# A change to a kernel

A Trainium2 kernel in raw Bass. Each change is traced through the code before it is run; then its result is given, and at the end why.

## The inputs

The reference program's inputs, by name, type and shape:

~~~text
x: float32 [4, 1024, 256]
cond_1024: float32 [4, 256]
ctx_1024: float32 [4, 77, 256]
L0_xcond_w_ada: float32 [256, 2304]
L0_xcond_b_ada: float32 [2304]
L0_xcond_w_qkv: float32 [256, 768]
L0_xcond_b_qkv: float32 [768]
L0_xcond_w_so: float32 [256, 256]
L0_xcond_b_so: float32 [256]
L0_xcond_w_q: float32 [256, 256]
L0_xcond_b_q: float32 [256]
L0_xcond_w_kv: float32 [256, 512]
L0_xcond_b_kv: float32 [512]
L0_xcond_w_co: float32 [256, 256]
L0_xcond_b_co: float32 [256]
L0_xcond_w_m1: float32 [256, 2048]
L0_xcond_b_m1: float32 [2048]
L0_xcond_w_m2: float32 [1024, 256]
L0_xcond_b_m2: float32 [256]
L1_xcond_ln_gamma: float32 [256]
L1_xcond_ln_beta: float32 [256]
L1_xcond_Wq: float32 [256, 256]
L1_xcond_Wk: float32 [256, 256]
L1_xcond_Wv: float32 [256, 256]
L1_xcond_router_W: float32 [768, 3]
L1_xcond_router_b: float32 [3]
L1_xcond_e_w1: float32 [3, 768, 512]
L1_xcond_e_b1: float32 [3, 512]
L1_xcond_e_w2: float32 [3, 512, 256]
L1_xcond_e_b2: float32 [3, 256]
L1_xcond_gate_w1: float32 [768, 256]
L1_xcond_gate_b1: float32 [256]
L1_xcond_gate_w2: float32 [256, 256]
L1_xcond_gate_b2: float32 [256]
L1_xcond_out_w: float32 [256, 256]
L1_xcond_out_b: float32 [256]
~~~

## The kernel

This version passes the check below. Parts that the changes do not touch are left out, as marked.

~~~python
from contextlib import ExitStack
import concourse.bass as bass
from concourse import mybir
F32 = mybir.dt.float32
BF16 = mybir.dt.bfloat16
ALU = mybir.AluOpType
ACT = mybir.ActivationFunctionType
AX = mybir.AxisListType
P = 128
NB, L, C = 4, 1024, 256
CB = C // P
WIN, SHIFT = 128, 64
TILES = 2
UT = TILES * WIN
UNITS = L // UT
H, D = 16, 16
SLOTS, PAIR, PAR = 4, 2, 2
HPS = PAIR * PAR
LC = 77
DV = D + 1
HID = 1024
HJ = HID // P
E = 3
RH = 2 * C
RB = RH // P
W1N = E * RH + C
W1B = W1N // P
EPS0, EPS1 = 1e-6, 1e-5
KNOCKED = -3.0e38
KNOCKED_BELOW = -2.9e38
_slots = ["s0", "p0", "s1", "p1"]
_cross = ["c0", "c1", "y0", "y1"]
BANK_JOBS = [
    ["q"] + [f"{x}{0}" for x in _slots] + ["o1"] + [f"{x}{0}" for x in _cross] + ["o2"],
# ... lines 35 to 43 stand in the diff
COLS = {}
_n = 0
for _name, _k in (("ada", 9 * CB), ("qkv", 3 * CB), ("q", CB), ("kv", 2 * CB), ("m1", 2 * HJ), ("gamma", CB),
                  ("beta", CB), ("e_b1", E * RB), ("gate_b1", CB), ("cond", NB * CB), ("e_b2", E * CB)):
    COLS[_name] = _n
    _n += _k
NCOL = _n
FIRST_ORDER = ["h00", "h01", "h10", "h11", "h20", "h21", "hg"]
TANH_ORDER = [f"m{j}" for j in range(HJ)] + FIRST_ORDER
TOPK_PER_UNIT = TILES * SLOTS * 4 * HPS
BIAS = ["so", "co", "mo", "e0", "e1", "e2", "g2"]
STEPS_A, STEPS_B = 2, 5
# ... lines 56 to 62 stand in the diff
    x_rows = x.rearrange("b l c -> (b l) c")
    out_rows = out.rearrange("b l c -> (b l) c")
    ctx_rows = ctx_in.rearrange("b l c -> (b l) c")
    with ExitStack() as stack:
        def sb(name, shape, dt=F32):
            return stack.enter_context(nc.sbuf_tensor(name, shape, dt))
        def sem(name):
            return stack.enter_context(nc.semaphore(name))
        Wqkv = sb("Wqkv", [P, CB, 3 * C])
        Wso = sb("Wso", [P, CB, C])
        Wso_g = sb("Wso_g", [P, CB, C])
        Wq2 = sb("Wq2", [P, CB, C])
        Wkv = sb("Wkv", [P, CB, 2 * C])
        Wco = sb("Wco", [P, CB, C])
        Wco_g = sb("Wco_g", [P, CB, C])
        Wm1 = sb("Wm1", [P, CB, 2 * HID])
# ... lines 79 to 107 left out
        vc = sb("vc", [LC, H, DV])
# ... lines 109 to 123 left out
        hA = sb("hA", [P, CB, UT])
        qT = sb("qT", [P, CB, UT])
        keys_or_knocked = sb("keys_or_knocked", [P, H * LC])
        km = keys_or_knocked[:, 0:PAR * CB * UT].rearrange("p (e f t) -> p e f t", e=PAR, f=CB)
        K = keys_or_knocked[:, 0:H * LC].rearrange("p (h c) -> p h c", h=H)
        va = sb("va", [P, TILES, H, DV])
        rmax = sb("rmax", [P, TILES, H])
        prob_or_scores = sb("prob_or_scores", [P, TILES * H * LC])
        prob = prob_or_scores[:, 0:H * P].rearrange("p (s i k) -> p s i k", s=SLOTS, i=HPS)
        S = prob_or_scores[:, :].rearrange("p (t h c) -> p t h c", t=TILES, h=H)
        probT = sb("probT", [P, SLOTS, HPS, P])
        rsum = sb("rsum", [P, TILES, H])
        on, oT, q2T = xnA, hA, qT
        on2 = prob_or_scores[:, 0:TILES * C].rearrange("p (t c) -> p t c", t=TILES)
        oT2 = km[:, 0]
        Dx = sb("Dx", [P, TILES, H, LC])
        M1 = sb("M1", [P, TILES, H, 8])
        M2 = sb("M2", [P, H, 8])
# ... lines 142 to 145 left out
        hE = gT[:, :, :].rearrange("p (a k) t -> p a k t", a=2)
# ... lines 147 to 176 left out
        psum = [stack.enter_context(nc.psum_tensor(f"bank{i}", [P, 512], F32)) for i in range(8)]
        full = [sem(f"full{i}") for i in range(8)]
        drained = [sem(f"drained{i}") for i in range(8)]
# ... lines 180 to 201 left out
        def wait_full(eng, name, u):
            bank, i, n = JOB[name]
            eng.wait_ge(full[bank], u * n + (i + 1))
        def wait_drained(eng, name, u):
            bank, i, n = JOB[name]
            eng.wait_ge(drained[bank], u * n + (i + 2))
        def wait_free(eng, name, u):
            bank, i, n = JOB[name]
            eng.wait_ge(drained[bank], u * n + (i + 1))
        def alone(eng):
            eng.sem_inc(passed, 1)
        def bank_of(name):
            return psum[JOB[name][0]]
# ... lines 215 to 227 left out
        def part_loads(dst, part):
            k = slice(part * CB, (part + 1) * CB)
            return [(dst[:, :, e * RH:(e + 1) * RH], ew1[e][:, k, :]) for e in range(E)] + \
                   [(dst[:, :, E * RH:W1N], gw1[:, k, :])]
# ... lines 232 to 235 left out
        rows_loads = [every_batch(ada[:, :, :].rearrange("b s c -> b (s c)"), b_ada)] + \
                     [every_batch(rows[:, i, :], v) for i, v in enumerate((b_so, b_co, b_m2))]
        wa_loads = [(Wso[:, :, :], blocks(w_so)), (Wco[:, :, :], blocks(w_co)), (Wqkv[:, :, :], blocks(w_qkv)),
                    (Wkv[:, :, :], blocks(w_kv)), (Wq2[:, :, :], blocks(w_q))]
        folded_loads = [every_batch(rrow[:, :], router_b), (out_row[:, :], rank1(out_b)), (rows[0:1, BIAS.index("g2"), :], rank1(gate_b2)),
# ... lines 241 to 250 left out
        def _(sp):
            for s in (*drained, mixed):
                sp.sem_inc(s, 1)
            sp.sem_inc(y_stored, 16)
# ... lines 255 to 288 left out
            sp.wait_ge(fold_read, FOLD_JOBS.index("anchor") + 1)
            for dst, src in evidence_loads:
                sp.dma_start(dst, src).then_inc(wb_loaded, 16)
            sp.wait_ge(fold_read, FOLD_JOBS.index("t01") + 1)
# ... lines 293 to 318 left out
        def _(pe):
            def prep_weights():
# ... lines 321 to 332 left out
                for n, w in enumerate((Wso, Wco)):
# ... lines 334 to 337 left out
                for n, sec in enumerate((1, 0, 4, 3, 7, 6)):
# ... lines 339 to 344 left out
            def fold_bank(name):
                n = FOLD_JOBS.index(name)
# ... lines 347 to 361 left out
            def fold_router():
# ... lines 363 to 368 left out
                pe.wait_ge(fold_read, FOLD_JOBS.index("r0") + 1)
# ... lines 370 to 388 left out
            def fold_qk():
                bk = fold_bank("MT")
                pe.wait_ge(fold_read, FOLD_JOBS.index("wq") + 1)
# ... lines 392 to 411 left out
            def fold_second(e):
                pe.wait_ge(fold_read, FOLD_JOBS.index(f"t{e}1") + 1)
# ... lines 414 to 459 left out
            def turn(name, src, u, sem_, per):
                wait_free(pe, name, u)
                pe.wait_ge(sem_, u * per + per)
                bk = bank_of(name)
# ... lines 464 to 466 left out
                m.then_inc(full[JOB[name][0]], 1)
            def feature_major(name, w, c0, src, u):
                wait_free(pe, name, u)
                bk = bank_of(name)
                for f in range(CB):
                    for k in range(CB):
                        m = pe.matmul(bk[:, f * UT:(f + 1) * UT], w[:, k, c0 + f * P:c0 + (f + 1) * P], src[:, k, :],
                                      start=(k == 0), stop=(k == CB - 1))
                m.then_inc(full[JOB[name][0]], 1)
            def bias_first(name, which):
                i = BIAS.index(which)
                lhsT = ones3 if i >= 3 else chooseB if which == "mo" else chooseA
                pe.matmul(bank_of(name)[:, :], lhsT[:, :], bias3[:, i:i + 1, :].to_broadcast([96, TILES, C]),
                          start=True, stop=False, skip_group_check=True)
            def token_major(name, src, w, nk, last=True):
                bk = bank_of(name)
                for k in range(nk):
                    for t in range(TILES):
                        m = pe.matmul(bk[:, t * C:(t + 1) * C], src[:, k, t * P:(t + 1) * P], w[:, k, :],
                                      start=False, stop=(k == nk - 1), skip_group_check=True)
# ... lines 487 to 504 stand in the diff
                    wait_drained(pe, "k", u)
                wait_free(pe, f"s{t}{s}", u)
                r, w = slice(32 * s, 32 * s + 32), slice(t * P, (t + 1) * P)
                for j in range(PAIR):
                    m = pe.matmul(psum[s][:, j * PAR * P:(j + 1) * PAR * P].rearrange("p (e k) -> p e k", e=PAR), qT[r, j, w], km[r, :, j, w],
                                  start=True, stop=True)
                m.then_inc(full[s], 1)
            def a_turn_probs(t, s, u):
                pe.wait_ge(probs, u * (TILES * SLOTS) + (t * SLOTS + s + 1))
                wait_free(pe, f"p{t}{s}", u)
                for i in range(HPS):
                    m = pe.transpose(psum[s][:, i * P:(i + 1) * P], prob[:, s, i, :], ident[:, :])
                m.then_inc(full[s], 1)
            def a_values(t, s, u):
                if s == 0:
# ... lines 520 to 523 left out
                for i in range(HPS):
                    h = head(s, i)
                    m = pe.matmul(psum[4][:, h * DV:(h + 1) * DV], probT[:, s, i, :], va[:, t, h, :], start=True, stop=True)
                if s == SLOTS - 1:
                    m.then_inc(full[4], 1)
            def a_turn_outputs(name, src, pv, u):
                wait_drained(pe, pv, u)
                wait_free(pe, name, u)
                bk = bank_of(name)
# ... lines 533 to 535 left out
                m.then_inc(full[JOB[name][0]], 1)
# ... lines 537 to 543 left out
            def a_query(u):
                wait_drained(pe, "ln2", u)
                feature_major("q2", Wq2, 0, hA, u)
            def a_cross_scores(t, s, u):
                if t == 0 and s == 0:
                    wait_drained(pe, "q2", u)
                wait_free(pe, f"c{t}{s}", u)
                r = slice(32 * s, 32 * s + 32)
                for j in range(PAIR):
                    m = pe.matmul(psum[s][:, j * PAR * LC:(j + 1) * PAR * LC].rearrange("p (e k) -> p e k", e=PAR),
                                  q2T[r, j, t * P:(t + 1) * P], kc[r, :, j, :], start=True, stop=True)
                m.then_inc(full[s], 1)
            def a_turn_picked(t, s, u):
# ... lines 557 to 561 left out
                m.then_inc(full[s], 1)
            def a_cross_values(t, s, u):
                if s == 0:
                    wait_free(pe, f"xv{t}", u)
                wait_drained(pe, f"y{t}{s}", u)
                for i in range(HPS):
                    h = head(s, i)
                    m = pe.matmul(psum[4][:, h * DV:(h + 1) * DV], probT[0:LC, s, i, :], vc[:, h, :], start=True, stop=True)
                if s == SLOTS - 1:
                    m.then_inc(full[4], 1)
            def b_hidden(j, u):
# ... lines 573 to 576 left out
                for half in range(2):
                    for k in range(CB):
                        c = half * HID + j * P
                        m = pe.matmul(bank_of(name)[:, half * UT:(half + 1) * UT], Wm1[:, k, c:c + P], hB[:, k, :],
                                      start=(k == 0), stop=(k == CB - 1))
                m.then_inc(full[JOB[name][0]], 1)
            def b_down(j, u):
# ... lines 584 to 590 left out
                if j == HJ - 1:
                    m.then_inc(full[7], 1)
            def b_turn_normed(u):
                turn("ln4", xnB, u, normed[3], TILES)
            def b_proto_scores(u):
                wait_drained(pe, "ln4", u)
# ... lines 597 to 601 left out
                m.then_inc(full[7], 1)
            def b_turn_weights(u):
                pe.wait_ge(proto_steps, u * 3 + 3)
                wait_free(pe, "wt", u)
                for t in range(TILES):
                    m = pe.transpose(bank_of("wt")[0:LC, t * P:(t + 1) * P], pw[:, t, :], ident[:, :])
                m.then_inc(full[JOB["wt"][0]], 1)
            def b_router(u):
# ... lines 610 to 613 left out
                m.then_inc(full[7], 1)
            def b_first_nx(name, c0, u):
                wait_free(pe, name, u)
                for n in range(2):
                    for k in range(CB):
                        pe.matmul(bank_of(name)[:, n * UT:(n + 1) * UT], W1nx[:, k, c0 + n * P:c0 + (n + 1) * P], nxT[:, k, :],
                                  start=(n == 0 and k == 0), stop=False, skip_group_check=True)
            def b_first_evidence(name, c0, u):
                for n in range(2):
                    m = pe.matmul(bank_of(name)[:, n * UT:(n + 1) * UT], Vp[:, c0 + n * P:c0 + (n + 1) * P], wT[:, :],
                                  start=False, stop=True, skip_group_check=True)
                m.then_inc(full[JOB[name][0]], 1)
            def b_first(name, c0, u):
                b_first_nx(name, c0, u)
                b_first_evidence(name, c0, u)
            def b_second(e, part, u):
                name = f"e{e}"
                if part == 0:
                    wait_free(pe, name, u)
                    bias_first(name, name)
                pe.wait_ge(gated, u * len(FIRST_ORDER) + (2 * e + part + 1))
                for k in (2 * part, 2 * part + 1):
                    for t in range(TILES):
                        m = pe.matmul(psum[7][:, t * C:(t + 1) * C], hE[:, e % 2, k, t * P:(t + 1) * P], W2p[:, e * RB + k, :],
                                      start=False, stop=(k == RB - 1), skip_group_check=True)
                if part == 1:
                    m.then_inc(full[7], 1)
            def b_gate(u):
                wait_free(pe, "g2", u)
                bias_first("g2", "g2")
                pe.wait_ge(gated, u * len(FIRST_ORDER) + len(FIRST_ORDER))
                token_major("g2", gs, Wg2, CB)
            def first_unit(u):
# ... lines 647 to 656 stand in the diff
                fold_gates(1)
                for s in range(SLOTS):
                    a_turn_probs(0, s, u)
                fold_gates(2)
                for s in range(SLOTS):
                    a_scores(1, s, u)
                fold_gates(3)
                pe.wait_ge(readA, 3)
                for s in range(SLOTS):
                    a_values(0, s, u)
                fold_mlp_gates(0)
                for s in range(SLOTS):
                    a_turn_probs(1, s, u)
                fold_mlp_gates(1)
                for s in range(SLOTS):
                    a_values(1, s, u)
                fold_router()
                a_turn_outputs("o1", on, "pv1", u)
# ... lines 675 to 682 left out
                for t in range(TILES):
                    for s in range(SLOTS):
                        a_cross_scores(t, s, u)
                fold_anchor()
                fold_turn_second(0)
                for s in range(SLOTS):
                    a_turn_picked(0, s, u)
                fold_second(0)
                for s in range(SLOTS):
                    a_cross_values(0, s, u)
                fold_turn_second(1)
                fold_second(1)
                fold_turn_second(2)
                for s in range(SLOTS):
                    a_turn_picked(1, s, u)
                fold_second(2)
                for s in range(SLOTS):
                    a_cross_values(1, s, u)
                a_turn_input(u + 1)
                a_turn_outputs("o2", on2, "xv1", u)
                a_project("o2", oT2, "co", Wco_g, u)
# ... lines 704 to 710 stand in the diff
                    wait_drained(pe, "xv1", ub)
                    alone(pe)
                    prep_b_context(first)
                if last is not None:
# ... lines 715 to 734 stand in the diff
                    pe.wait_ge(readA, last * 3 + 3)
                turn("ln3", xnB, ub, normed[2], TILES)
                a_turn_probs(0, 0, ua)
                b_hidden(0, ub)
                a_turn_probs(0, 1, ua)
                b_hidden(1, ub)
                a_turn_probs(0, 2, ua)
                a_turn_probs(0, 3, ua)
                a_scores(1, 0, ua)
                b_hidden(2, ub)
                a_scores(1, 1, ua)
                if first is not None:
                    pe.wait_ge(gatedB, first * HJ + HJ)
                b_down(0, ub)
                a_scores(1, 2, ua)
                a_scores(1, 3, ua)
# ... lines 751 to 765 left out
                a_values(1, 2, ua)
                a_values(1, 3, ua)
                b_down(3, ub)
                a_turn_outputs("o1", on, "pv1", ua)
                b_down(4, ub)
                if last is not None:
                    pe.wait_ge(gatedA, last * 4 + 4)
                a_project("o1", oT, "so", Wso_g, ua)
                b_hidden(6, ub)
                b_down(5, ub)
                b_hidden(7, ub)
                a_turn_query(ua)
                b_down(6, ub)
                a_query(ua)
                b_down(7, ub)
# ... lines 781 to 798 stand in the diff
                for s in range(SLOTS):
                    a_turn_picked(0, s, ua)
                b_first("h20", 2 * RH, ub)
                a_cross_values(0, 0, ua)
                a_cross_values(0, 1, ua)
                b_second(1, 0, ub)
                a_cross_values(0, 2, ua)
                a_cross_values(0, 3, ua)
                b_second(1, 1, ub)
                b_first("h21", 2 * RH + 2 * P, ub)
                b_first("hg", 3 * RH, ub)
# ... lines 810 to 820 stand in the diff
                a_project("o2", oT2, "co", Wco_g, ua)
            prep_weights()
            first_unit(0)
            with pe.Fori(0, NB) as b:
                both(b * UNITS + 1, b * UNITS, first=b)
                with pe.Fori(1, UNITS - 1) as r:
                    u = b * UNITS + r
                    both(u + 1, u)
                both(b * UNITS + UNITS, b * UNITS + (UNITS - 1), last=b + 1)
        @block.scalar
        def _(act):
            def copy_job(dst, name, u, view=None):
                wait_full(act, name, u)
                act.activation(dst, bank_of(name)[:, :] if view is None else view, ACT.Copy).then_inc(drained[JOB[name][0]], 1)
            def modulate(dst, name, u, scale, shift):
                wait_full(act, name, u)
                for f in range(CB):
                    i = act.activation(dst[:, f, :], bank_of(name)[:, f * UT:(f + 1) * UT], ACT.Identity,
                                       bias=shift(f), scale=scale(f))
                i.then_inc(drained[JOB[name][0]], 1)
            def add_bias(dst, name, u, c0):
                wait_full(act, name, u)
                for f in range(CB):
                    i = act.activation(dst[:, f, :], bank_of(name)[:, f * UT:(f + 1) * UT], ACT.Identity,
                                       bias=cols[:, c0 + f:c0 + f + 1])
                i.then_inc(drained[JOB[name][0]], 1)
            def a_modulate(name, u, first):
                modulate(hA, name, u, lambda f: modA[:, first + f:first + f + 1], lambda f: modA[:, first + CB + f:first + CB + f + 1])
            def a_keys(u):
                wait_full(act, "k", u)
                for e, m in enumerate((maskE, maskO)):
                    for f in range(CB):
# ... lines 853 to 858 stand in the diff
            def a_copy_turned(t, s, u, kind, np_=P):
                name = f"{kind}{t}{s}"
                wait_full(act, name, u)
                act.activation(probT[0:np_, s], psum[s][0:np_, :].rearrange("p (i q) -> p i q", i=HPS), ACT.Copy)\
                   .then_inc(drained[s], 1)
            def a_copy_outputs(name, dst, u):
                copy_job(dst[:, :, :].rearrange("p f t -> p (f t)"), name, u)
            def a_copy_scores(t, s, u):
                wait_full(act, f"c{t}{s}", u)
                act.activation(S[:, t, s * HPS:(s + 1) * HPS, :], psum[s][:, 0:HPS * LC].rearrange("p (i c) -> p i c", i=HPS),
                               ACT.Copy).then_inc(drained[s], 1)
            def a_cross_exp(t, half, u):
                act.wait_ge(shifted, u * (TILES * SLOTS) + (2 * (2 * t + half) + 2))
                g = slice(half * (H // 2), (half + 1) * (H // 2))
                act.activation(Dx[:, t, g], Dx[:, t, g], ACT.Exp, scale=float(D) ** -0.5).then_inc(cross_exp, 1)
            def b_tanh_mlp(j, u):
# ... lines 875 to 878 left out
                act.activation(tb[tb_of(name)][:, 0:UT], bank_of(name)[:, 0:UT], ACT.Tanh, bias=b1half[:, j:j + 1], scale=0.5)
                c = COLS["m1"] + j
                act.activation(gT[:, j, :], bank_of(name)[:, 0:UT], ACT.Identity, bias=cols[:, c:c + 1]).then_inc(tanh_done, 1)
            def b_tanh_first(name, dst, d0, n0, u):
                i = FIRST_ORDER.index(name)
                if i >= 2:
                    act.wait_ge(gated, u * len(FIRST_ORDER) + (i - 1))
                wait_full(act, name, u)
                for n in range(2):
                    act.activation(tb[tb_of(name)][:, n * UT:(n + 1) * UT], bank_of(name)[:, n * UT:(n + 1) * UT], ACT.Tanh,
                                   bias=betaH[:, n0 + n:n0 + n + 1], scale=0.5)
                for n in range(2):
                    o = dst[:, d0 + n, :]
                    if n == 0:
                        act.activation(o, bank_of(name)[:, 0:UT], ACT.Identity, bias=betaF[:, n0:n0 + 1]).then_inc(tanh_done, 1)
                    else:
                        act.activation(o, bank_of(name)[:, UT:2 * UT], ACT.Identity, bias=betaF[:, n0 + 1:n0 + 2])\
                           .then_inc(drained[JOB[name][0]], 1)
            def b_modulate(u):
                modulate(hB, "ln3", u, lambda f: modB[:, f:f + 1], lambda f: modB[:, CB + f:CB + f + 1])
            def b_affine(u):
                g, c = COLS["gamma"], COLS["beta"]
                modulate(nxT, "ln4", u, lambda f: cols[:, g + f:g + f + 1], lambda f: cols[:, c + f:c + f + 1])
            def b_proto_exp(u):
                wait_drained(act, "ps", u)
                act.activation(pw[:, :, :], pw[:, :, :], ACT.Exp, scale=float(C) ** -0.5).then_inc(proto_exp, 1)
            def b_copy_weights(u):
                wait_full(act, "wt", u)
                act.activation(wT[:, :], bank_of("wt")[0:LC, 0:UT], ACT.Copy).then_inc(drained[JOB["wt"][0]], 1)
            def b_route_exp(u):
                act.wait_ge(route_steps, u * 5 + 2)
                act.activation(rl[:, :, :], rl[:, :, :], ACT.Exp).then_inc(route_exp, 1)
            def b_gate_tanh(u):
                wait_full(act, "g2", u)
                act.activation(tg[:, :], psum[7][:, :], ACT.Tanh, scale=0.5).then_inc(drained[7], 1)
# ... lines 914 to 919 stand in the diff
                    a_copy_turned(0, s, u, "p")
                for s in range(SLOTS):
                    a_exp(1, s, u)
                for s in range(SLOTS):
                    a_copy_turned(1, s, u, "p")
                a_copy_outputs("o1", oT, u)
                a_modulate("ln2", u, 2 * CB)
                add_bias(q2T, "q2", u, COLS["q"])
                for t in range(TILES):
                    for s in range(SLOTS):
                        a_copy_scores(t, s, u)
                for t in range(TILES):
                    a_cross_exp(t, 0, u)
                    a_cross_exp(t, 1, u)
                    for s in range(SLOTS):
                        a_copy_turned(t, s, u, "y", LC)
                a_copy_outputs("o2", oT2, u)
            def both(ua, ub, first=None, last=None):
                if last is not None:
# ... lines 939 to 944 stand in the diff
                b_modulate(ub)
                a_exp(0, 1, ua)
                a_copy_turned(0, 0, ua, "p")
                a_exp(0, 2, ua)
                b_tanh_mlp(0, ub)
                a_exp(0, 3, ua)
                a_copy_turned(0, 1, ua, "p")
                b_tanh_mlp(1, ub)
                a_copy_turned(0, 2, ua, "p")
                a_copy_turned(0, 3, ua, "p")
                b_tanh_mlp(2, ub)
                for s in range(SLOTS):
                    a_exp(1, s, ua)
                b_tanh_mlp(3, ub)
                b_tanh_mlp(4, ub)
                a_copy_turned(1, 0, ua, "p")
                a_copy_turned(1, 1, ua, "p")
                b_tanh_mlp(5, ub)
                a_copy_turned(1, 2, ua, "p")
                a_copy_turned(1, 3, ua, "p")
                a_copy_outputs("o1", oT, ua)
                b_tanh_mlp(6, ub)
                b_tanh_mlp(7, ub)
                a_modulate("ln2", ua, 2 * CB)
                add_bias(q2T, "q2", ua, COLS["q"])
# ... lines 970 to 983 stand in the diff
                b_tanh_first("h10", hE[:, 1], 0, 4, ub)
                b_tanh_first("h11", hE[:, 1], 2, 6, ub)
                for s in range(SLOTS):
                    a_copy_turned(0, s, ua, "y", LC)
                b_tanh_first("h20", hE[:, 0], 0, 8, ub)
                a_cross_exp(1, 0, ua)
                b_tanh_first("h21", hE[:, 0], 2, 10, ub)
                a_cross_exp(1, 1, ua)
                b_tanh_first("hg", gs, 0, 12, ub)
                for s in range(SLOTS):
                    a_copy_turned(1, s, ua, "y", LC)
                a_copy_outputs("o2", oT2, ua)
                b_gate_tanh(ub)
            act.wait_ge(init_read, 1)
            act.activation(tanhT[:, :, :], cols[:, COLS["cond"]:COLS["cond"] + NB * CB].rearrange("p (b k) -> p k b", k=CB),
# ... lines 999 to 1009 left out
        def _(pool):
# ... lines 1011 to 1021 left out
            def gate_a(b):
                for n, (dst, w) in enumerate(((Wso_g, Wso), (Wco_g, Wco))):
# ... lines 1024 to 1057 left out
            pool.memset(va[:, :, :, :], 1.0).then_inc(consts, 1)
# ... lines 1059 to 1075 left out
        def _(dve):
# ... lines 1077 to 1096 left out
            def prep_weights():
                dve.wait_ge(consts, 9)
                for m, o in ((maskE, 0), (maskO, D)):
                    cv = ident[:, :].rearrange("p (s d) -> p s d", d=32)[:, :, o:o + D]
# ... lines 1101 to 1112 left out
                for n, col in enumerate((COLS["qkv"] + 2 * CB, COLS["kv"] + CB)):
                    chain(dve.tensor_copy(bv4[:, n], cols[:, col:col + CB].rearrange("p (k a) -> p k a", a=1).to_broadcast([P, CB, NB])))
                chain(dve.tensor_scalar(b1half[:, :], cols[:, COLS["m1"]:COLS["m1"] + HJ], 0.5, None, ALU.mult))
                for e, m in enumerate((maskE, maskO)):
# ... lines 1117 to 1125 left out
                def read_mods():
                    v = psum[7][:, 0:12 * NB].rearrange("p (n b) -> p b n", b=NB)
                    for n, one in enumerate((1.0, 0.0, 1.0, 0.0, 1.0, 0.0)):
# ... lines 1129 to 1139 left out
            def read_fold(name, *ops):
                n = FOLD_JOBS.index(name)
# ... lines 1142 to 1155 left out
            def fold_expert_biases():
                dve.wait_ge(folded_loaded, 16 * len(folded_loads))
                e0 = BIAS.index("e0")
# ... lines 1159 to 1161 left out
                dve.wait_ge(fold_read, FOLD_JOBS.index("b2") + 1)
# ... lines 1163 to 1194 left out
            def context_keys(b):
                dve.wait_ge(fullA, b * 3 + 2)
                alone(dve)
                for f in range(CB):
                    for e, m in enumerate((maskE, maskO)):
# ... lines 1200 to 1203 left out
            def context_values(b):
                dve.wait_ge(fullA, b * 3 + 3)
                alone(dve)
                dve.tensor_copy(vc[:, :, 0:D], psum[4][0:LC, 0:C].rearrange("p (h d) -> p h d", h=H)).then_inc(readA, 1)
# ... lines 1208 to 1219 left out
                dve.tensor_copy(GpR[:, :, 0:LC], psum[4][:, C:C + CB * LC].rearrange("p (k c) -> p k c", k=CB)).then_inc(readB, 1)
            def prep_b_evidence(b, k):
                dve.wait_ge(fullB, b * 5 + 2 + k)
                alone(dve)
                c0, c1 = k * 512, min((k + 1) * 512, W1N + E)
                dve.tensor_copy(Vp[:, c0:c1], psum[7 - k][0:LC, 0:c1 - c0]).then_inc(readB, 1)
            def ln_stats(i, src, u):
                for t in range(TILES):
                    dve.bn_stats(stat[i][:, t, :], src[:, t, :]).then_inc(stats[i], 1)
                dve.wait_ge(stats[i], u * 4 + 2)
                alone(dve)
                for t in range(TILES):
                    dve.bn_aggr(mv[i][:, t, :], stat[i][:, t, :]).then_inc(stats[i], 1)
            def ln_apply(i, src, dst, u):
                dve.wait_ge(rstds[i], u * 2 + 2)
                dve.wait_ge(stats[i], u * 4 + 4)
# ... lines 1236 to 1245 stand in the diff
                    c = COLS["qkv"] + f
                    i = dve.tensor_scalar(qT[:, f, :], bank_of("q")[:, f * UT:(f + 1) * UT], cols[:, c:c + 1], None, ALU.add)
                i.then_inc(drained[JOB["q"][0]], 1)
            def slot_scores(s):
                return psum[s][:, :].rearrange("p (i k) -> p i k", i=HPS)
            def a_max(t, s, u):
                wait_full(dve, f"s{t}{s}", u)
                dve.tensor_reduce(rmax[:, t, s * HPS:(s + 1) * HPS], slot_scores(s), AX.X, ALU.max).then_inc(row_max, 1)
            def a_subtract(t, s, u):
                dve.wait_ge(row_max, u * (TILES * SLOTS) + (t * SLOTS + s + 1))
                dve.tensor_tensor(prob[:, s], slot_scores(s), rmax[:, t, s * HPS:(s + 1) * HPS].rearrange("p (i a) -> p i a", a=1)
                                  .to_broadcast([P, HPS, P]), ALU.subtract).then_inc(drained[s], 1)
            def a_softmax(t, slots, u):
                for n, s in enumerate(slots):
                    a_max(t, s, u)
# ... lines 1261 to 1263 left out
            def a_normalise(n, name, dst, t, u):
                wait_full(dve, name, u)
                v = psum[4][:, 0:H * DV].rearrange("p (h d) -> p h d", h=H)
                dve.reciprocal(rsum[:, t, :], v[:, :, D]).then_inc(sums_inverted, 1)
                dve.wait_ge(sums_inverted, u * 4 + n + 1)
                dve.tensor_tensor(dst[:, t, :].rearrange("p (h d) -> p h d", h=H), v[:, :, 0:D],
                                  rsum[:, t, :].rearrange("p (h a) -> p h a", a=1).to_broadcast([P, H, D]), ALU.mult)\
                   .then_inc(drained[4], 1)
            def a_residual(dst, src, name, u):
                wait_full(dve, name, u)
                dve.tensor_tensor(dst[:, :, :].rearrange("p t c -> p (t c)"), src[:, :, :].rearrange("p t c -> p (t c)"),
                                  bank_of(name)[:, :], ALU.add).then_inc(drained[JOB[name][0]], 1)
# ... lines 1276 to 1293 left out
            def a_pick(t, half, u):
                dve.wait_ge(cross_exp, u * (TILES * 2) + (2 * t + half + 1))
                dve.wait_ge(topk, u * TOPK_PER_UNIT + topk_base(t, 2 * half + 1) + 4 * HPS)
                g = slice(half * (H // 2), (half + 1) * (H // 2))
                dve.scalar_tensor_tensor(Dx[:, t, g].rearrange("p h c -> p (h c)"), K[:, g, :].rearrange("p h c -> p (h c)"), KNOCKED_BELOW,
                                         Dx[:, t, g].rearrange("p h c -> p (h c)"), ALU.is_lt, ALU.mult).then_inc(picked, 1)
            def b_swiglu(j, u):
                name = f"m{j}"
                w = tb_of(name)
                dve.wait_ge(tanh_done, u * len(TANH_ORDER) + (TANH_ORDER.index(name) + 1))
# ... lines 1304 to 1306 left out
                dve.scalar_tensor_tensor(gT[:, j, :], bank_of(name)[:, UT:2 * UT], cols[:, c:c + 1], gT[:, j, :], ALU.add, ALU.mult)\
                   .then_inc(drained[JOB[name][0]], 1)
# ... lines 1309 to 1312 left out
            def b_proto_shift(u):
# ... lines 1314 to 1320 left out
                dve.tensor_tensor(pw[:, :, :], v, pm[:, :].rearrange("p (t a) -> p t a", a=1).to_broadcast([P, TILES, LC]),
                                  ALU.subtract).then_inc(drained[7], 1)
# ... lines 1323 to 1330 left out
            def b_route_shift(u):
# ... lines 1332 to 1334 left out
                dve.tensor_tensor(rl[:, :, :], v, rn[:, :, :], ALU.add)\
                   .then_inc(drained[7], 1)
# ... lines 1337 to 1349 left out
            def b_mix(e, u):
# ... lines 1351 to 1362 left out
                i.then_inc(drained[7], 1)
            def b_finish(u):
                wait_drained(dve, "g2", u)
                flat = lambda a: a[:, :, :].rearrange("p t c -> p (t c)")
                dve.scalar_tensor_tensor(flat(acc), tg[:, :], 1.0, flat(acc), ALU.add, ALU.mult).then_inc(mixed, 1)
                dve.wait_ge(mixed, u + 2)
                dve.tensor_tensor(flat(acc), flat(x2), flat(acc), ALU.add).then_inc(y_ready, 1)
            def a_load(u):
                dve.wait_ge(x_loaded, u * 48 + 48)
            def a_norm_input(u):
                a_load(u)
                ln_stats(0, xin, u)
            def first_unit(u):
                a_norm_input(u)
                ln_apply(0, xin, xnA, u)
# ... lines 1378 to 1384 stand in the diff
                fold_gates(2)
                a_softmax(1, range(SLOTS), u)
                fold_gates(3)
                a_normalise(0, "pv0", on, 0, u)
                fold_mlp_gates(0)
                fold_mlp_gates(1)
                prep_bias_rows()
                a_normalise(1, "pv1", on, 1, u)
                fold_router()
                fold_expert_biases()
                a_residual(x1, xin, "so", u)
                wait_drained(dve, "so", u)
                ln_stats(1, x1, u)
                fold_turn_qk()
                ln_apply(1, x1, xnA, u)
                fold_qk()
                three_parts(1, BIAS.index("e0"), len(BIAS))
                for s in range(SLOTS):
                    a_topk(0, s, u)
                a_pick(0, 0, u)
                a_topk(1, 0, u)
                a_pick(0, 1, u)
                fold_anchor()
                fold_turn_second(0)
                a_topk(1, 1, u)
                fold_second(0)
# ... lines 1411 to 1417 left out
                a_normalise(2, "xv0", on2, 0, u)
# ... lines 1419 to 1422 left out
                a_normalise(3, "xv1", on2, 1, u)
# ... lines 1424 to 1426 left out
            def both(ua, ub, first=None, last=None):
                if last is not None:
                    wait_drained(dve, "ln2", ub)
                    alone(dve)
                    prep_a(last)
                ln_stats(2, x2, ub)
                a_bias_queries(ua)
                if first is not None:
                    prep_b(first)
                    prep_b_context(first)
                if last is not None:
                    context_turned(last)
                ln_apply(2, x2, xnB, ub)
                if first is not None:
                    prep_b_evidence(first, 0)
# ... lines 1442 to 1448 stand in the diff
                if last is not None:
                    context_values(last)
                a_softmax(0, range(SLOTS), ua)
                b_swiglu(0, ub)
                b_swiglu(1, ub)
                a_softmax(1, (0, 1), ua)
                b_swiglu(2, ub)
                a_softmax(1, (2, 3), ua)
                b_swiglu(3, ub)
                b_swiglu(4, ub)
                a_normalise(0, "pv0", on, 0, ua)
                b_swiglu(5, ub)
                a_normalise(1, "pv1", on, 1, ua)
                a_residual(x1, xin, "so", ua)
                wait_drained(dve, "so", ua)
# ... lines 1464 to 1482 left out
                b_silu("h00", hE[:, 0], 0, ub)
                a_pick(0, 0, ua)
                b_silu("h01", hE[:, 0], 2, ub)
# ... lines 1486 to 1488 left out
                b_silu("h10", hE[:, 1], 0, ub)
                b_mix(0, ub)
                a_norm_input(ua + 1)
                b_silu("h11", hE[:, 1], 2, ub)
# ... lines 1493 to 1496 left out
                b_silu("h20", hE[:, 0], 0, ub)
                a_pick(1, 0, ua)
                a_pick(1, 1, ua)
                a_normalise(2, "xv0", on2, 0, ua)
                b_mix(1, ub)
                b_silu("h21", hE[:, 0], 2, ub)
                b_silu("hg", gs, 0, ub)
                b_mix(2, ub)
                a_normalise(3, "xv1", on2, 1, ua)
# ... lines 1506 to 1539 left out
~~~

## The check

Each version is built for the chip and then run in the instruction-level simulator with its race detector on. The run must end, and the outputs must be finite and agree with the reference within bounds. A version can fail by a data race, a semaphore race, a deadlock, NaN or inf, wrong values, a read of memory that it has not written, or a refusal by the build. The simulator fills memory that was never written with NaN and refuses most reads of bytes that still belong to an earlier tile.

## Change 1, to the kernel above

~~~diff
--- before.py
+++ after.py
@@ -35,9 +35,9 @@
     [f"{x}{1}" for x in _slots] + ["so"] + [f"{x}{1}" for x in _cross] + ["co"],
     ["k"] + [f"{x}{2}" for x in _slots] + ["ln2"] + [f"{x}{2}" for x in _cross],
     ["ln1", "v"] + [f"{x}{3}" for x in _slots] + ["q2"] + [f"{x}{3}" for x in _cross],
-    ["pv0", "pv1", "xv0", "xv1"],
+    ["pv0", "pv1", "h10", "xv0", "xv1"],
     ["ln3", "m1", "m3", "m5", "m7", "h01", "h11", "h21"],
-    ["m0", "m2", "m4", "m6", "ln4", "h00", "h10", "h20", "hg"],
+    ["m0", "m2", "m4", "m6", "ln4", "h00", "h20", "hg"],
     ["mo", "ps", "wt", "rt", "e0", "e1", "e2", "g2"],
 ]
 JOB = {name: (bank, i, len(jobs)) for bank, jobs in enumerate(BANK_JOBS) for i, name in enumerate(jobs)}
@@ -56,7 +56,7 @@
 def topk_base(t, s):
     return (t * SLOTS + s) * 4 * HPS
 def tb_of(name):
-    return JOB[name][0] - 5
+    return 1 - TANH_ORDER.index(name) % 2
 def bass_pixart_experts(nc, x, cond, ctx_in, w_ada, b_ada, w_qkv, b_qkv, w_so, b_so, w_q, b_q, w_kv, b_kv,
                         w_co, b_co, w_m1, b_m1, w_m2, b_m2, gamma, beta, wq1, wk1, wv1, router_w, router_b,
                         e_w1, e_b1, e_w2, e_b2, gate_w1, gate_b1, gate_w2, gate_b2, out_w, out_b, out):
@@ -487,18 +487,19 @@
                 m.then_inc(full[JOB[name][0]], 1)
             def a_turn_input(u):
                 turn("ln1", xnA, u, normed[0], TILES)
+            def a_k(u):
+                wait_drained(pe, "ln1", u)
+                feature_major("k", Wqkv, C, hA, u)
             def a_q(u):
-                wait_drained(pe, "ln1", u)
                 feature_major("q", Wqkv, 0, hA, u)
-            def a_k(u):
-                feature_major("k", Wqkv, C, hA, u)
-            def a_v(u):
-                wait_free(pe, "v", u)
-                for t in range(TILES):
-                    for k in range(CB):
-                        m = pe.matmul(bank_of("v")[:, t * C:(t + 1) * C], hA[:, k, t * P:(t + 1) * P], Wqkv[:, k, 2 * C:3 * C],
-                                      start=(k == 0), stop=(k == CB - 1))
-                m.then_inc(full[JOB["v"][0]], 1)
+            def a_v(t, u):
+                if t == 0:
+                    wait_free(pe, "v", u)
+                for k in range(CB):
+                    m = pe.matmul(bank_of("v")[:, t * C:(t + 1) * C], hA[:, k, t * P:(t + 1) * P], Wqkv[:, k, 2 * C:3 * C],
+                                  start=(k == 0), stop=(k == CB - 1))
+                if t == TILES - 1:
+                    m.then_inc(full[JOB["v"][0]], 1)
             def a_scores(t, s, u):
                 if t == 0 and s == 0:
                     wait_drained(pe, "q", u)
@@ -647,10 +648,11 @@
                 pe.wait_ge(init_read, 9)
                 a_turn_input(u)
                 context_turned(0)
+                a_k(u)
                 a_q(u)
-                a_k(u)
                 context_keys(0)
-                a_v(u)
+                a_v(0, u)
+                a_v(1, u)
                 context_values(0)
                 for s in range(SLOTS):
                     a_scores(0, s, u)
@@ -704,7 +706,7 @@
                 pe.wait_ge(wb_loaded, 16 * (len(wb_loads) + len(evidence_loads)))
                 pe.wait_ge(prepared_b, 1)
             def both(ua, ub, first=None, last=None):
-                a_q(ua)
+                a_k(ua)
                 if first is not None:
                     for name in ("hg", "h21", "g2"):
                         wait_drained(pe, name, ub - 1)
@@ -715,20 +717,23 @@
                     wait_drained(pe, "xv1", ub)
                     alone(pe)
                     context_turned(last)
-                a_k(ua)
+                a_q(ua)
                 if first is not None:
                     prep_b_evidence(first, 0)
                     prep_b_evidence(first, 1)
                 if last is not None:
                     context_keys(last)
-                a_v(ua)
+                a_v(0, ua)
                 if first is not None:
                     prep_b_evidence(first, 2)
                     prep_b_evidence(first, 3)
                 if last is not None:
                     context_values(last)
-                for s in range(SLOTS):
-                    a_scores(0, s, ua)
+                a_scores(0, 0, ua)
+                a_scores(0, 1, ua)
+                a_v(1, ua)
+                a_scores(0, 2, ua)
+                a_scores(0, 3, ua)
                 if first is not None:
                     pe.wait_ge(readB, first * 5 + 5)
                 if last is not None:
@@ -781,18 +786,19 @@
                 for s in range(SLOTS):
                     a_cross_scores(0, s, ua)
                 a_cross_scores(1, 0, ua)
+                a_cross_scores(1, 1, ua)
                 b_turn_normed(ub)
-                a_cross_scores(1, 1, ua)
+                a_cross_scores(1, 2, ua)
+                a_cross_scores(1, 3, ua)
                 b_proto_scores(ub)
                 b_first_nx("h00", 0, ub)
-                a_cross_scores(1, 2, ua)
+                b_first_nx("h01", 2 * P, ub)
                 b_turn_weights(ub)
-                b_first_nx("h01", 2 * P, ub)
-                a_cross_scores(1, 3, ua)
+                b_first_nx("h10", RH, ub)
                 b_router(ub)
                 b_first_evidence("h00", 0, ub)
                 b_first_evidence("h01", 2 * P, ub)
-                b_first("h10", RH, ub)
+                b_first_evidence("h10", RH, ub)
                 b_second(0, 0, ub)
                 b_second(0, 1, ub)
                 b_first("h11", RH + 2 * P, ub)
@@ -810,11 +816,9 @@
                 for s in range(SLOTS):
                     a_turn_picked(1, s, ua)
                 b_second(2, 0, ub)
-                a_cross_values(1, 0, ua)
-                a_cross_values(1, 1, ua)
+                for s in range(SLOTS):
+                    a_cross_values(1, s, ua)
                 b_second(2, 1, ub)
-                a_cross_values(1, 2, ua)
-                a_cross_values(1, 3, ua)
                 a_turn_input(ua + 1)
                 a_turn_outputs("o2", on2, "xv1", ua)
                 b_gate(ub)
@@ -853,6 +857,10 @@
                         i = act.activation(km[:, e, f, :], bank_of("k")[:, f * UT:(f + 1) * UT], ACT.Identity,
                                            bias=kbias[:, e, f:f + 1], scale=m[:, 0:1])
                 i.then_inc(drained[JOB["k"][0]], 1)
+            def a_copy_values(u):
+                wait_full(act, "v", u)
+                act.activation(va[:, :, :, 0:D], bank_of("v")[:, :].rearrange("p (t h d) -> p t h d", t=TILES, h=H), ACT.Copy)\
+                   .then_inc(drained[JOB["v"][0]], 1)
             def a_exp(t, s, u):
                 wait_drained(act, f"s{t}{s}", u)
                 act.activation(prob[:, s], prob[:, s], ACT.Exp, scale=float(D) ** -0.5).then_inc(probs, 1)
@@ -914,6 +922,7 @@
             def stage_a(u):
                 a_modulate("ln1", u, 0)
                 a_keys(u)
+                a_copy_values(u)
                 for s in range(SLOTS):
                     a_exp(0, s, u)
                 for s in range(SLOTS):
@@ -939,6 +948,7 @@
                     act.wait_ge(doneA, last + 1)
                 a_modulate("ln1", ua, 0)
                 a_keys(ua)
+                a_copy_values(ua)
                 a_exp(0, 0, ua)
                 if first is not None:
                     act.wait_ge(doneB, first + 1)
@@ -970,14 +980,14 @@
                 for s in range(SLOTS):
                     a_copy_scores(0, s, ua)
                 a_copy_scores(1, 0, ua)
+                a_copy_scores(1, 1, ua)
                 b_affine(ub)
-                a_copy_scores(1, 1, ua)
+                a_copy_scores(1, 2, ua)
+                a_copy_scores(1, 3, ua)
                 b_proto_exp(ub)
-                a_copy_scores(1, 2, ua)
                 b_copy_weights(ub)
-                a_copy_scores(1, 3, ua)
+                b_tanh_first("h00", hE[:, 0], 0, 0, ub)
                 b_route_exp(ub)
-                b_tanh_first("h00", hE[:, 0], 0, 0, ub)
                 a_cross_exp(0, 0, ua)
                 b_tanh_first("h01", hE[:, 0], 2, 2, ub)
                 a_cross_exp(0, 1, ua)
@@ -1236,10 +1246,6 @@
                 for t in range(TILES):
                     dve.tensor_scalar(dst[:, t, :], src[:, t, :], mv[i][:, t, 0:1], rstd[i][:, t:t + 1], ALU.subtract, ALU.mult)\
                        .then_inc(normed[i], 1)
-            def a_copy_values(u):
-                wait_full(dve, "v", u)
-                dve.tensor_copy(va[:, :, :, 0:D], bank_of("v")[:, :].rearrange("p (t h d) -> p t h d", t=TILES, h=H))\
-                   .then_inc(drained[JOB["v"][0]], 1)
             def a_bias_queries(u):
                 wait_full(dve, "q", u)
                 for f in range(CB):
@@ -1378,7 +1384,6 @@
                 context_turned(0)
                 a_bias_queries(u)
                 context_keys(0)
-                a_copy_values(u)
                 context_values(0)
                 a_softmax(0, range(SLOTS), u)
                 fold_gates(1)
@@ -1442,7 +1447,6 @@
                     prep_b_evidence(first, 1)
                 if last is not None:
                     context_keys(last)
-                a_copy_values(ua)
                 if first is not None:
                     prep_b_evidence(first, 2)
                     prep_b_evidence(first, 3)
~~~

### Trace

1. Hunks in diff order.
 - BANK_JOBS: "h10" moves from bank 6 to bank 4, between "pv1" and "xv0". Bank 4 goes from 4 jobs to 5 and bank 6 from 9 to 8.
 - `tb_of`: from bank number minus 5 to parity in TANH_ORDER.
 - PE `a_k`/`a_q`/`a_v`: the ln1 wait moves to `a_k`, and `a_v` is split by `t` (bank 3).
 - PE `first_unit` and the top of `both`: k before q, and in `both` the halves of v around `a_scores(0, 0)` and `(0, 1)`.
 - PE cross section: c11 to c13 move earlier, h01's nx half moves, and h10 is split into nx and evidence.
 - PE tail: `a_cross_values(1, s)` is gathered before `b_second(2, 1)`.
 - ACT: a new `a_copy_values` writes `va` and increments drained[3]. It is called after `a_keys` in `stage_a` and `both`. The c1x copies and `b_tanh_first("h00")` move.
 - DVE: `a_copy_values` is removed from three places.

2. `tb_of`. TANH_ORDER is m0..m7 (0 to 7), then h00 8, h01 9, h10 10, h11 11, h20 12, h21 13, hg 14. Even indices give 1 and odd indices give 0. The old values were m0 in bank 6 giving 1, m1 in bank 5 giving 0, h10 in bank 6 giving 1, hg giving 1. Each name keeps its buffer, and h10 does not become index -1.

3. k before q. `a_k` now holds `wait_drained(pe, "ln1", u)`, and `a_q` follows on the same engine queue, so hA is ready for both. The banks differ (k in 2, q in 0), and `feature_major` takes `wait_free` for each. In `first_unit` the order is k, q, v, so no read of hA goes ahead of the wait.

4. v in halves. "v" is job 1 of bank 3, so `wait_free` at t == 0 asks drained[3] >= 2 at u = 0: the seed 1 plus ln1. The increment of full[3] sits on the last matmul of t == 1. Both halves use `start=(k == 0)`, and each accumulation finishes before the other half begins; the interposed `a_scores(0, 0)` and `(0, 1)` write banks 0 and 1. s02 is in bank 2 behind k, and s03 in bank 3 waits for v to be drained. No cycle arises: v's second half needs nothing from ACT after `a_keys`, and s00 needs only the q and k drains.

5. `va` on ACT. Who orders the ACT write against the pool memset `pool.memset(va[:, :, :, :], 1.0).then_inc(consts, 1)`? DVE `prep_weights` waits `consts` at 9. Its call site is not printed. If it precedes the units, normed[0] orders the PE's ln1 and v after it, and `wait_full(act, "v", u)` carries that to ACT. For the next unit, the earlier readers are the pv matmuls. ACT passed `a_copy_outputs("o1", ...)`, whose full comes after PE's `wait_drained(pe, pv, u)` for pv1, so those reads are over. An ACT read of fp32 PSUM into SBUF is legal. The waits in `a_values` that protect its read of `va` are in left-out lines 520-523.

6. What goes with the removed DVE block: its `wait_full` on v and its increment of drained[3]. Both are recreated on ACT, once per unit, so bank 3's count is unchanged. DVE's following reads of s03 rest on `wait_full(dve, "s03", u)`, which PE issues after drained v.

7. Bank 4's numbering. Jobs are now pv0 0, pv1 1, h10 2, xv0 3, xv1 4, with n = 5. The formulas are `wait_free`: drained >= u*5 + i + 1, and `wait_full`: full >= u*5 + i + 1. These demand that bank 4 is filled and drained in exactly this order, five times per value of u. Yet pv and xv are called with `ua`, and h10 with `ub`. Does h10 run between pv1 and xv0 for the same u? In `both(b * UNITS + 1, b * UNITS, first=b)` the first call has ua = 1, ub = 0, so h10 of unit 0 runs only there. Unit 0's pv and xv run in `first_unit(0)`.

8. `first_unit(0)` by numbers. SP seeds each drained semaphore with 1 through `for s in (*drained, mixed): sp.sem_inc(s, 1)`.
 - `a_values(0, ...)` ends in full[4] = 1. `a_normalise(0, "pv0", ...)` waits full[4] >= 1 and makes drained[4] = 2.
 - pv1: full[4] = 2, drained[4] = 3. `a_turn_outputs("o1", on, "pv1", u)` needs drained[4] >= 0 + 1 + 2 = 3, which is met.
 - `a_cross_values(0, 0, 0)` runs `wait_free(pe, "xv0", 0)`: drained[4] >= 0*5 + 3 + 1 = 4. The value is 3.
 The missing increment would be h10's drain of unit 0.

9. Can anything else raise drained[4] to 4? The printed sites for bank 4 are `a_normalise` (`.then_inc(drained[4], 1)`) and, newly, `b_tanh_first("h10", ...)` through `drained[JOB[name][0]]`. The next `a_normalise` is for xv0, and it waits full[4] >= 4 while full[4] stays 2. The context jobs that use psum[4] count on readA and readB, and the fold jobs printed wait on fold_read. ACT reaches `b_tanh_first("h10", ...)` only in its `both`, and PE feeds h10 only in its `both`, after `first_unit`. PE is an in-order instruction stream standing at the xv0 wait. Left-out lines were written for a bank of four jobs with `u * 4` counts in use; no printed line adds an increment for a skipped h10.

10. Even past the gate: if drained[4] somehow reached 4, xv0's completion would put full[4] at 3, while DVE's `wait_full(dve, "xv0", 0)` asks 4. So both sides of the xv0 handshake are one short. On every schedule PE waits for h10 of unit 0, which PE itself would issue later.

11. Does something fail earlier in `first_unit`? k, q, v, the scores, the probabilities and o1 keep exact counts (steps 3 to 6). The c-jobs of banks 0 to 3 keep their numbering. The bank 5 and 6 jobs of unit 0 have not begun. No race shows on the printed lines before the xv0 wait.

12. Remaining places, briefly. In `both`, c11 to c13 are copied by ACT in the order PE makes them, and their waits are per bank. In bank 6 the B order m0, m2, m4, m6, ln4, h00, h20, hg matches the issue order with n = 8. Gathering `a_cross_values(1, s)` keeps the per-slot `wait_drained`. The h10 call in `both`, with `ub`, would also use counts one unit behind bank 4's A jobs: at ub = 0 its `wait_full` asks only full[4] >= 3. This lies behind the hang and is not reached.

13. Weighing: the moved copy of `va` and the split of v hold on what is printed. The new job in bank 4 belongs to the other stage's unit, so the first unit has no h10 to account for index 2. The forecast is a deadlock in `first_unit(0)`: PE at `wait_free(pe, "xv0", 0)` with drained[4] at 3 against 4, certain on every schedule and ahead of the possible semaphore fault around h10.

Verdict before the run: it deadlocks (chance of passing: 3 in 100).

### Result

The version deadlocked.

~~~text
DeadlockException: Deadlock detected!
simulate(): machine quiescent with 22 timeline(s) still parked — deadlock:
  core 0 I-119: parked on SemWait { wait: SyncWait { sync_type: semaphore, id: 169, ant_name: Some("fold_read"), wait_mode: sem_ge_imm, wait_value: Some(25), wait_reg: None }, receive_overhead_ns: 0 }
  core 0 I-2884: parked on SemWait { wait: SyncWait { sync_type: semaphore, id: 100, ant_name: Some("full0"), wait_mode: sem_ge_imm, wait_value: Some(10), wait_reg: None }, receive_overhead_ns: 8 }
  core 0 I-3768: parked on SemWait { wait: SyncWait { sync_type: semaphore, id: 167, ant_name: Some("prepared_b"), wait_mode: sem_ge_imm, wait_value: Some(1), wait_reg: None }, receive_overhead_ns: 8 }
  core 0 I-4573: parked on SemWait { wait: SyncWait { sync_type: semaphore, id: 104, ant_name: Some("full4"), wait_mode: sem_ge_imm, wait_value: Some(4), wait_reg: None }, receive_overhead_ns: 7 }
[cut]
~~~

## Trying a fix

Steps 8 to 10 found it: full4 >= 4 is DVE's xv0 wait, while full[4] stands at 2. The PE wait for drained[4] >= 4 is not printed, the list being cut. Step 12's lagging h10 count, ub instead of ua, needs mending too.

~~~diff
--- before.py
+++ after.py
@@ -42,4 +42,5 @@
 ]
 JOB = {name: (bank, i, len(jobs)) for bank, jobs in enumerate(BANK_JOBS) for i, name in enumerate(jobs)}
+JOB["h10"] = (4, BANK_JOBS[4].index("h10") + len(BANK_JOBS[4]), len(BANK_JOBS[4]))
 COLS = {}
 _n = 0
@@ -675,4 +676,7 @@
                 fold_router()
                 a_turn_outputs("o1", on, "pv1", u)
+                wait_drained(pe, "pv1", u)
+                pe.sem_inc(full[4], 1)
+                pe.sem_inc(drained[4], 1)
                 fold_expert_biases()
                 pe.wait_ge(prepared, 1)
~~~

The two PE increments stand in for the absent h10, so xv0 finds drained[4] at 4 and then full[4] at 4. They follow the wait for pv1's drain. Index 7 makes h10 of ub count in unit ub + 1, after pv1 and before xv0. The risks are a left-out line that counts bank 4 by other means, a semaphore race over the increments, and a fault in the reordered cross section that the deadlock hid. They leave a pass likely. Chance of passing: 80 in 100.

The patched version passed the check.

The patched version passed, which shows the two hunks together let the run end with right values; neither was tested alone, and it was not run on a chip. The patch cures the fault: the skipped h10 is accounted for once, and later ones are counted in the next unit's slot. The added wait repeats the one in `a_turn_outputs`. No part of the change is given up, and no other printed place needs mending.

## Why change 1 failed

The rule comes from the code: `wait_free`, `wait_full` and `wait_drained` multiply u by the length of the bank's list, so `full` and `drained` must each advance once per u for every index in the list, by the job itself or by an increment in its place.

Before the change bank 4 held only pv and xv jobs, which `first_unit` runs too, and h10 shared bank 6 with other jobs of its own stage.

A chip would hang too: the Trainium skill's page on debugging hangs lists unsatisfiable semaphore waits as a cause. This is not run on a chip.

The trace in hindsight. Step 8 decided it, and step 10's second half names the wait that the message prints. Step 5 rested on an unprinted call site and on left-out lines for the memset order and the read of `va`; step 9 leaned on left-out lines for further increments. The deadlock settles that none supplies the missing one. The late-unit fault in step 12, h10 asking only `full[4] >= 3` at ub = 0, is absent from the patched version, where it asks 8. The passing run supports the va move and the split of v in the simulator only.

To carry over. When a job moves into a bank whose other jobs belong to a different pipeline stage, run the counters through the prologue unit and check that every index is counted in both semaphores there, by its job or by increments in its place, and that the job's index allows for any difference between the unit numbers of the two stages, as h10's index of 7 does in the patched version.
